# A change to a kernel

A Trainium2 kernel in raw Bass. Each change is traced through the code before it is run; then its result is given, and at the end why.

## The inputs

From the reference program:

~~~python
kernel_name = 'mk_early_fusion_embed_d1_tok_img256_r4_3d9cda'
~~~

The reference program's inputs, by name, type and shape:

~~~text
x: float32 [8, 3, 224, 224]
x_txt: int32 [8, 77]
L0_tok_ln1_g: float32 [192]
L0_tok_ln1_b: float32 [192]
L0_tok_W1: float32 [192, 64]
L0_tok_b1: float32 [64]
L0_tok_ln2_g: float32 [64]
L0_tok_ln2_b: float32 [64]
L0_tok_Wp1: float32 [64, 64]
L0_tok_bp1: float32 [64]
L0_tok_lnp_g: float32 [64]
L0_tok_lnp_b: float32 [64]
L0_tok_Wp2: float32 [64, 64]
L0_tok_bp2: float32 [64]
L0_txt_tables: float32 [18, 1025, 64]
L0_attn_ln_gamma: float32 [64]
L0_attn_ln_beta: float32 [64]
L0_attn_W_qkv: float32 [768, 64]
L0_attn_W_gate: float32 [256, 64]
L0_attn_b_gate: float32 [256]
L0_attn_W_final: float32 [64, 256]
L0_attn_b_final: float32 [64]
L0_ffn_attention_mask: float32 [8, 1, 1, 1024]
L0_ffn_wr: float32 [64, 1]
L0_ffn_br: float32 [1]
L0_ffn_w1: float32 [64, 256]
L0_ffn_b1: float32 [256]
L0_ffn_w2: float32 [256, 64]
L0_ffn_b2: float32 [64]
~~~

## The kernel

This version passes the check below. Parts that the changes do not touch are left out, as marked.

~~~python
from contextlib import ExitStack
import numpy as np
import concourse.bass as bass
from concourse import mybir
from concourse.alu_op_type import AluOpType as ALU
F32 = mybir.dt.float32
BF16 = mybir.dt.bfloat16
I32 = mybir.dt.int32
ACT = mybir.ActivationFunctionType
AX = mybir.AxisListType
RMAX = bass.bass_isa.ReduceOp.max
B = 8
C, HW, PS = 3, 224, 8
GR = HW // PS
NI = GR * GR
L = 77
NU = NI + L
SEQ = 3 * NI + L
T = 7
PI, PT = NI // T, L // T
P = PI + PT
QW = GR // T
D = 64
# ... lines 24 to 26 left out
HQ = 4
# ... lines 28 to 30 left out
SIZES = range(3, 21)
NS = len(SIZES)
# ... lines 33 to 35 left out
KP = 96
BANK = 512
W4 = 4 * P
# ... lines 39 to 53 stand in the diff
    "first": body_jobs(True, False),
    "steady": body_jobs(True, True),
    "last": body_jobs(False, True),
    "epilogue": [j for s in sorted(FFN_JOBS) for j in FFN_JOBS[s]],
}
def slots_of(body):
    at = [(n - len(BODIES[body])) % SLOTS for n in range(len(BODIES[body]))]
# ... lines 61 to 77 left out
def build(nc, x, x_txt, p, out):
    ctx = ExitStack()
    with ctx:
        def sb(name, shape, dt=F32):
            return ctx.enter_context(nc.sbuf_tensor(name, shape, dt))
        def sem(name):
            return ctx.enter_context(nc.semaphore(name))
# ... lines 85 to 88 left out
        before = sb("before", [128, P])
# ... lines 90 to 130 left out
        x2 = sb("x2", [P, T, D])
        x2T = sb("x2T", [KP, NI])
        y2 = x2
# ... lines 134 to 138 left out
        uT = sb("uT", [KP, NU])
        nT = sb("nT", [KP, NU])
        qparts = sb("qparts", [128, 3, NU], BF16)
        kparts = sb("kparts", [128, 3, NU], BF16)
        rest = {k: sb(f"rest_{k}", [128, NU]) for k in "qk"}
        qs = [sb(f"qs{g}", [128, HQ, 2, NU], BF16) for g in range(2)]
        ks = [sb(f"ks{g}", [128, HQ, 2, NU], BF16) for g in range(2)]
        v = [sb(f"v{g}", [P, T, HQ * DH]) for g in range(2)]
        gate = [sb(f"gate{g}", [128, NU]) for g in range(2)]
        e_flat = sb("e_flat", [128, 2 * HQ * NU])
# ... lines 149 to 154 left out
        negmax = sb("negmax", [P, 2, HQ])
        s_all = sb("s_all", [P, 2, HQ])
        s_txt = sb("s_txt", [P, 2, HQ])
        den = sb("den", [P, 2, HQ])
        rden = sb("rden", [P, 2, HQ])
# ... lines 160 to 163 left out
        wT = sb("wT", [KP, NU])
# ... lines 165 to 192 left out
        ids_now_ready = sem("ids_now_ready")
        rows_in = sem("rows_in")
        text_ready = sem("text_ready")
# ... lines 196 to 201 stand in the diff
        silu_ready = sem("silu_ready")
        u_ready = sem("u_ready")
        n_ready = sem("n_ready")
        hub_ready = sem("hub_ready")
        q_top_ready = sem("q_top_ready")
        k_top_ready = sem("k_top_ready")
        q_mid_ready = sem("q_mid_ready")
        k_mid_ready = sem("k_mid_ready")
        q_parts_ready = sem("q_parts_ready")
        k_parts_ready = sem("k_parts_ready")
        q_placed = sem("q_placed")
        k_placed = sem("k_placed")
        negmax_ready = sem("negmax_ready")
# ... lines 215 to 221 left out
        gelu_ready = sem("gelu_ready")
# ... lines 223 to 228 left out
        def wait(eng, s, value):
            if not (isinstance(value, int) and value <= 0):
                eng.wait_ge(s, value)
        def settle(eng):
            eng.sem_inc(settled)
        class Job:
# ... lines 235 to 240 left out
            def wait_filled(self, eng):
                eng.wait_ge(filled[self.k], self.n + 1)
            def wait_drained(self, eng):
                eng.wait_ge(drained[self.k], self.n + 1)
            def fill(self, ins):
                ins.then_inc(filled[self.k], 1)
            def drain(self, ins):
                ins.then_inc(drained[self.k], 1)
# ... lines 249 to 254 left out
            def sync(self):
                if self.n:
                    self.eng.wait_ge(self.sem, self.n)
# ... lines 258 to 269 left out
        def pieces(n):
            return [(a, min(n, a + BANK)) for a in range(0, n, BANK)]
# ... lines 272 to 279 left out
        def _(sp):
# ... lines 281 to 318 left out
            sp.wait_ge(consts_ready, 1)
# ... lines 320 to 322 left out
            load_w(col[0:D, 7:8], p["L0_ffn_wr"], True)
            load_w(col[D:D + 1, 7:8], one(p["L0_ffn_br"]), True)
# ... lines 325 to 342 stand in the diff
                    load(h_all[PI:P, b, t, :], text[t:L:T, :], text_placed)
            def store(b):
                for c in range(3):
                    sp.wait_ge(out_ready, 3 * b + c + 1)
                    n = P if c == 2 else PI
                    load(out[b, c * NI:c * NI + n * T, :].rearrange("(p t) d -> p t d", t=T), o_c[c][0:n, :, :], stored)
            def prologue():
                sp.wait_ge(patches_normed, 1)
# ... lines 351 to 353 left out
            def iteration(body, b, nxt, prev):
                place_quad(b, 1, 2 * b + 1)
                if nxt:
                    sp.wait_ge(patches_normed, b + 2)
# ... lines 358 to 368 left out
        def _(pool):
# ... lines 370 to 391 left out
            step(pool.affine_select(out=images[:, :], in_=images[:, :], compare_op=ALU.is_gt, fill=0.0,
                                     base=PI, pattern=[[0, P]], channel_multiplier=-1))
            step(pool.affine_select(out=v_weight[:, :], in_=v_weight[:, :], compare_op=ALU.is_gt, fill=0.5,
# ... lines 395 to 404 stand in the diff
                        in_offset=bass.IndirectOffsetOnAxis(ap=ids_now[:, n:n + 1], axis=0)).then_inc(rows_in, 16)
            def finish_rstd(k, b, parts):
# ... lines 407 to 412 left out
            def make_hub(b):
# ... lines 414 to 416 left out
                pool.tensor_tensor(h_all[:, b, :, :], h_all[:, b, :, :],
                                   bf_rep[0:P, :].unsqueeze(1).to_broadcast([P, T, D]), ALU.add).then_inc(hub_ready, 1)
            def low_part(parts, k, mid_ready, parts_ready, turn):
                pool.wait_ge(mid_ready, turn + 1)
                pool.tensor_tensor(parts[:, 2, :], rest[k][:, :], parts[:, 1, :], ALU.subtract).then_inc(parts_ready, 1)
            def low_parts(turn):
                low_part(qparts, "q", q_mid_ready, q_parts_ready, turn)
                low_part(kparts, "k", k_mid_ready, k_parts_ready, turn)
            def make_base(b):
                pool.wait_ge(w_ready, b + 1)
                wait(pool, out_ready, 3 * b)
                pool.tensor_tensor(base[:, :, :], h2[:, :, :], w[:, :, :], ALU.add).then_inc(base_ready, 1)
# ... lines 429 to 439 left out
            def finish(body, c, b):
                pool.wait_ge(take_ready, b + 1)
                Job(body, "C5", c).wait_drained(pool)
                wait(pool, stored, 48 * b)
                for k in range(3):
                    if k:
                        pool.wait_ge(out_ready, 3 * b + k)
                    else:
                        wait(pool, out_ready, 3 * b)
                    chain(pool.tensor_tensor(o_c[k][:, :, :], ys[:, :, :],
                                             take[:, k, :].unsqueeze(2).to_broadcast([P, T, D]), ALU.mult))
                    chain.sync()
# ... lines 452 to 458 stand in the diff
                finish_rstd("n", 0, P)
                make_hub(0)
# ... lines 461 to 479 stand in the diff
                    finish_rstd("u", b + 1, P)
                    finish_rstd("n", b + 1, P)
                if prev:
# ... lines 483 to 498 left out
        def _(act):
            chain = Chain(act, "act_chain")
            def copy(dst, src, **kw):
                return act.activation(dst, src, ACT.Copy, **kw)
            def evict(body, name, b, dst, rows_, parts):
                j = Job(body, name, b)
                j.wait_filled(act)
                j.drain(fold(copy, dst, j.tile, rows_, parts))
            def prepare_weights():
# ... lines 508 to 535 left out
                j.drain(copy(wqkv[D:D + 1, INNER:3 * INNER], j.tile[0:1, INNER:3 * INNER]))
                j = Job("prologue", "W7", 0)
                j.wait_filled(act)
                j.drain(copy(ids[:, :, :], j.tile[0:L, 0:NS * B].rearrange("p (n b) -> p n b", n=NS)))
            def evict_patches(body, b):
                for k, name in enumerate(("A1", "A2")):
                    evict(body, name, b, pnT[0:FC, k, :], FC, PI)
            def silu(body, b):
                j = Job(body, "A6", b)
                j.wait_filled(act)
                j.drain(fold(lambda o, i: act.activation(o, i, ACT.Identity, scale=col[0:D, 2:3], bias=col[0:D, 3:4]),
                             zT[:, :], j.tile, D, PI))
                j.wait_drained(act)
                act.activation(x3T[0:D, :], zT[:, :], ACT.Tanh, scale=0.5).then_inc(silu_in_ready, 1)
            def evict_tokens(body, b, dst_b):
# ... lines 551 to 563 stand in the diff
                j.drain(act.activation(v[g][:, :, :], j.tile[0:P, 0:T * HQ * DH].rearrange("p (t n) -> p t n", t=T),
                                       ACT.Copy, scale=v_weight[0:P, :]))
            def gates(body, b, g):
# ... lines 567 to 578 stand in the diff
                act.wait_ge((q_parts_ready, k_parts_ready)[g], turn)
                j.drain(copy(hz[g][:, :], j.tile[:, 0:NU]))
            def gelu_tanh(b, g):
                act.wait_ge(gelu_arg_ready, 2 * b + g + 1)
                act.activation(hT[g][:, :], hT[g][:, :], ACT.Tanh, scale=0.7978845608028654).then_inc(gelu_tanh_ready, 1)
            def evict_route(body, c, b):
                j = Job(body, "C2", c)
                j.wait_filled(act)
                wait(act, cand_ready, b)
                j.drain(copy(route[:, :], j.tile[0:P, 0:NU]))
# ... lines 589 to 595 stand in the diff
                evict("prologue", "A9", 0, nT[0:D, :], D, P)
                top_parts("prologue", 0, 0, 0)
                evict_values("prologue", 0, 0)
                gates("prologue", 0, 0)
# ... lines 600 to 640 stand in the diff
                evict_route(body, b, b)
                gelu_z(body, b, 0, 2 * b + 2)
                gelu_z(body, b, 1, 2 * b + 2)
                gelu_tanh(b, 0)
# ... lines 645 to 647 left out
        def _(dve):
            chain = Chain(dve, "dve_chain")
            def stats(k, b, src, parts):
# ... lines 651 to 658 left out
            def normalize(k, b, dst, src, parts):
# ... lines 660 to 667 left out
            def patch_stats(b):
                dve.wait_ge(patches_in, 16 * QW * C * (b + 1))
                stats("p", b, patch_tile, PI)
# ... lines 671 to 685 stand in the diff
                                         op0=ALU.add, op1=ALU.mult).then_inc(silu_ready, 1)
            def pick_ids(b):
                wait(dve, rows_in, 16 * NS * b)
                dve.tensor_copy(ids_now[:, :], ids[:, :, b]).then_inc(ids_now_ready, 1)
            def sum_text(b):
                dve.wait_ge(rows_in, 16 * NS * (b + 1))
                wait(dve, text_placed, 16 * T * b)
                chain(dve.tensor_reduce(out=text[:, :], in_=rows[:, :, :].rearrange("p n d -> p d n"), axis=AX.X, op=ALU.add))
                chain.sync()
                dve.tensor_scalar(text[:, :], text[:, :], 1.0 / (NS + 1), None, ALU.mult).then_inc(text_ready, 1)
            def u_stats(body, c, b):
                Job(body, "A7", c).wait_drained(dve)
                dve.wait_ge(text_placed, 16 * T * (b + 1))
                stats("u", b, lambda t: h_all[:, b, t, :], P)
            def u_norm(b):
                wait(dve, hub_ready, b)
                normalize("u", b, lambda t: u[:, t, :], lambda t: h_all[:, b, t, :], P).then_inc(u_ready, 1)
            def n_stats(b):
                dve.wait_ge(u_ready, b + 1)
# ... lines 705 to 736 stand in the diff
            def gate_output(b, g):
                dve.wait_ge(av_done, b * STEPS + T * (g + 1))
                dve.scalar_tensor_tensor(out=og[g][:, :], in0=gate[g][:, :], scalar=1.0, in1=o_acc[:, 0:NU],
                                         op0=ALU.add, op1=ALU.mult).then_inc(o_drained, 1)
            def add_residual(body, c, b):
# ... lines 742 to 744 left out
                wait(dve, base_ready, b)
                j.drain(dve.tensor_tensor(h2[:, :, :], j.tile[0:P, 0:T * D].rearrange("p (t d) -> p t d", t=T),
                                          h_all[:, b, :, :], ALU.add))
            def w_stats(body, c, b):
                Job(body, "F", c).wait_drained(dve)
                stats("w", b, lambda t: h2[:, t, :], P)
            def w_norm(b):
                normalize("w", b, lambda t: w[:, t, :], lambda t: h2[:, t, :], P).then_inc(w_ready, 1)
            def own_route(body, c):
# ... lines 754 to 757 left out
            def count_above(tiles):
                for t in tiles:
                    chain.sync()
                    chain(dve.tensor_scalar(cmp[:, :], route[:, :], w_tok[:, t:t + 1], 0.0, ALU.is_gt, ALU.add,
                                            accum_out=cnt_all[:, t:t + 1]))
                    chain.sync()
                    chain(dve.tensor_reduce(out=cnt_txt[:, t:t + 1],
                                            in_=cmp[:, :].rearrange("p (t q) -> p t q", t=T)[:, :, PI:P],
                                            axis=AX.XY, op=ALU.add))
            def candidates(b):
# ... lines 768 to 777 left out
            def tied_tokens(b):
# ... lines 779 to 783 left out
            def selection(body, c, b):
# ... lines 785 to 805 left out
            def gelu_product(b, g):
                dve.wait_ge(gelu_tanh_ready, 2 * b + g + 1)
                dve.scalar_tensor_tensor(out=hT[g][:, :], in0=hT[g][:, :], scalar=1.0, in1=hz[g][:, :],
                                         op0=ALU.add, op1=ALU.mult).then_inc(gelu_ready, 1)
# ... lines 810 to 815 left out
            def hash_text():
# ... lines 817 to 832 left out
                for k in range(2, SIZES[-1] + 1):
                    now, last = k % 2, (k + 1) % 2
# ... lines 835 to 852 left out
            def bias_rows():
# ... lines 854 to 856 left out
                j.drain(dve.tensor_tensor(w1[FC:FC + 1, 1, :], j.tile[0:1, 0:D], row[0:1, 0:D], ALU.add))
                j = Job("prologue", "W6", 0)
                j.wait_filled(dve)
                j.drain(dve.tensor_tensor(wp1[D:D + 1, :], j.tile[0:1, 0:D], row[0:1, D:2 * D], ALU.add))
            def prologue():
                patch_stats(0)
                hash_text()
                patch_norm(0)
# ... lines 865 to 950 stand in the diff
                w_norm(b)
                own_route(body, b)
                count_above(range(T))
                candidates(b)
# ... lines 955 to 961 left out
        def _(pe):
            def job(body, name, c):
                j = Job(body, name, c)
                j.wait_free(pe)
                return j
# ... lines 967 to 1015 left out
            def patch_transposes(body, c, b):
                pe.wait_ge(patches_normed, b + 1)
                for k, name in enumerate(("A1", "A2")):
                    transposes(job(body, name, c), lambda t: pn[:, t, k * FC:(k + 1) * FC], PI, FC)
# ... lines 1020 to 1040 stand in the diff
                if g == 0:
                    Job(body, "A9", c).wait_drained(pe)
                for i, name in enumerate("qk"):
                    a = i * INNER + g * 128
                    project(job(body, f"{name}{g}", c), 128, wqkv[:, a:a + 128], nT)
            def values_gates(body, c, g):
                j = job(body, f"v{g}", c)
                a = 2 * INNER + g * 128
                for t in range(T):
                    ins = pe.matmul(j.tile[0:P, t * 128:(t + 1) * 128], nT[:, t * P:(t + 1) * P], wqkv[:, a:a + 128],
# ... lines 1051 to 1069 stand in the diff
                if t == 0:
                    wait(pe, o_drained, 2 * b + s // T)
                for a, z in pieces(NU):
                    for h in range(HQ):
# ... lines 1074 to 1077 left out
            def output_projection(body, c, b):
                pe.wait_ge(o_drained, 2 * (b + 1))
                token_major(job(body, "F", c), P, [(og[g][:, :], wfinal[:, g, :]) for g in range(2)])
            def w_transposes(body, c, b):
                pe.wait_ge(w_ready, b + 1)
                transposes(job(body, "C1", c), lambda t: w[:, t, :], P, D)
            def routing(body, c):
                Job(body, "C1", c).wait_drained(pe)
                project(job(body, "C2", c), P, wroute[:, :], wT)
            def hidden(body, c, g):
                project(job(body, f"C{3 + g}", c), 128, wh[:, g * 128:(g + 1) * 128], wT)
            def route_transposes(body, c):
                Job(body, "C2", c).wait_drained(pe)
# ... lines 1091 to 1095 left out
            def ffn_out(body, c, b):
                pe.wait_ge(gelu_ready, 2 * (b + 1))
                token_major(job(body, "C5", c), P, [(hT[g][:, :], wy[:, g, :]) for g in range(2)])
            def count_ties(body, c, b):
                pe.wait_ge(tied_ready, b + 1)
                j = job(body, "C6", c)
                pe.matmul(j.tile[0:P, 0:1], before[0:P, :], tied_sum[:, :], start=True, stop=True)
                j.fill(pe.matmul(j.tile[0:P, 1:2], images[0:P, :], tied_sum[:, :], start=True, stop=True))
            def prologue():
# ... lines 1105 to 1159 stand in the diff
                        attend(b - 1, STEPS - 1)
            def epilogue(body, b):
                attend(b, STEPS - 1)
# ... lines 1163 to 1190 left out
~~~

## The check

Each version is built for the chip and then run in the instruction-level simulator with its race detector on. The run must end, and the outputs must be finite and agree with the reference within bounds. A version can fail by a data race, a semaphore race, a deadlock, NaN or inf, wrong values, a read of memory that it has not written, or a refusal by the build. The simulator fills memory that was never written with NaN and refuses most reads of bytes that still belong to an earlier tile. The race detector takes semaphore waits and drains, with what follows from them, as order. Queue order serves between TensorE's matmuls and transposes, except in the row-tile case below; on another engine it does not order a compute instruction's write after an earlier compute instruction's read, whatever the distance. It also counts as data races, when nothing orders them, two engines on one PSUM bank and 32-partition quadrant, reads included; two matmuls from different row tiles of one tiling mode into one bank and quadrant; and two Pool instructions in which different Q7 cores both read or both write the same 16 partitions, the cores being counted from each operand's start partition. A wait on an engine's compute instruction covers its earlier compute instructions. Most reads of SBUF or PSUM bytes last written under another tensor's name are refused, padding included.

## Change 1, to the kernel above

~~~diff
--- before.py
+++ after.py
@@ -39,15 +39,18 @@
 SLOTS = 3
 STEPS = 2 * T
 PARTS = [((0, 0), (0, 2)), ((0, 1), (1, 2)), ((1, 0), (2, 0)), ((1, 1), (2, 1))]
-PATCH_JOBS = {2: ["A1", "A2"], 3: ["A3"], 4: ["A4"], 5: ["A5"], 6: ["A6"], 7: ["A7"], 9: ["A8", "A9"],
-              10: ["q0", "k0"], 11: ["v0", "g0"]}
-OWN_JOBS = {0: ["q1", "k1"], 2: ["v1", "g1"]}
-FFN_JOBS = {2: ["F"], 4: ["C1"], 5: ["C2"], 6: ["C3", "C2b"], 7: ["C4"], 10: ["C5"], 11: ["C6"]}
+PATCH_JOBS = {(1, 1): ["A1", "A2"], (2, 0): ["A3"], (3, 3): ["A4"], (4, 2): ["A5"], (6, 1): ["A6"], (7, 2): ["A7"],
+              (9, 2): ["A8"], (10, 1): ["A9"], (11, 0): ["q0", "k0"], (11, 3): ["v0", "g0"]}
+OWN_JOBS = {(0, 1): ["q1", "k1"], (3, 0): ["v1", "g1"]}
+FFN_JOBS = {(1, 3): ["F"], (4, 0): ["C1"], (5, 0): ["C2"], (5, 1): ["C3"], (6, 0): ["C2b"], (7, 0): ["C4"],
+            (10, 2): ["C5"], (11, 1): ["C6"]}
 def body_jobs(nxt, prev):
     names = []
     for s in range(STEPS):
-        names += [f"s{s}.{h}" for h in range(HQ)]
-        names += (FFN_JOBS.get(s, []) if prev else []) + OWN_JOBS.get(s, []) + (PATCH_JOBS.get(s, []) if nxt else [])
+        for h in range(HQ):
+            at = (s, h)
+            names += [f"s{s}.{h}"]
+            names += (FFN_JOBS.get(at, []) if prev else []) + OWN_JOBS.get(at, []) + (PATCH_JOBS.get(at, []) if nxt else [])
     return names
 BODIES = {
     "prologue": ["W1", "W2", "W3", "W4", "W5", "W6", "W7"] + [j for s in sorted(PATCH_JOBS) for j in PATCH_JOBS[s]],
@@ -196,6 +199,8 @@
         text_placed = sem("text_placed")
         patches_in = sem("patches_in")
         patches_normed = sem("patches_normed")
+        x_normed = sem("x_normed")
+        y_normed = sem("y_normed")
         var_ready = {k: sem(f"var_ready_{k}") for k in mv}
         rstd_ready = {k: sem(f"rstd_ready_{k}") for k in mv}
         silu_in_ready = sem("silu_in_ready")
@@ -325,18 +330,22 @@
             load_w(wh[0:D, :], p["L0_ffn_w1"])
             load_w(wh[D:D + 1, :], one(p["L0_ffn_b1"]))
             assert count[0] == NW + 7
-            def place(parts, dst, side, s):
+            def place(parts, dst, side, blocks, s):
                 for h in range(HQ):
-                    for r, passes in enumerate(PARTS):
-                        i, j = passes[0][side], passes[1][side]
+                    for r in blocks:
+                        i, j = PARTS[r][0][side], PARTS[r][1][side]
                         src = parts[DH * h:DH * h + DH, i:j + 1:max(j - i, 1), :] if j > i else \
                             parts[DH * h:DH * h + DH, i:i + 1, :].to_broadcast([DH, 2, NU])
                         load(dst[DH * r:DH * r + DH, h, :, :], src, s)
             def place_quad(b, g, turn):
+                sp.wait_ge(q_mid_ready, turn + 1)
+                place(qparts, qs[g], 0, (0, 1), q_placed)
+                sp.wait_ge(k_mid_ready, turn + 1)
+                place(kparts, ks[g], 1, (2, 3), k_placed)
                 sp.wait_ge(q_parts_ready, turn + 1)
-                place(qparts, qs[g], 0, q_placed)
+                place(qparts, qs[g], 0, (2, 3), q_placed)
                 sp.wait_ge(k_parts_ready, turn + 1)
-                place(kparts, ks[g], 1, k_placed)
+                place(kparts, ks[g], 1, (0, 1), k_placed)
             def place_text(b):
                 sp.wait_ge(text_ready, b + 1)
                 for t in range(T):
@@ -395,10 +404,10 @@
                                      base=PI, pattern=[[0, 1]], channel_multiplier=-1))
             pool.memset(ys[:, :, :], 0.0).then_inc(consts_ready, 1)
             pool.wait_ge(consts_ready, 1)
-            def gather(b):
+            def gather(b, sizes):
                 pool.wait_ge(ids_now_ready, b + 1)
                 settle(pool)
-                for n in range(NS):
+                for n in sizes:
                     pool.indirect_dma_start(
                         out=rows[:, n, :], out_offset=None,
                         in_=p["L0_txt_tables"].rearrange("n r d -> (n r) d"),
@@ -452,7 +461,7 @@
                     pool.tensor_tensor(o_c[k][:, :, :], o_c[k][:, :, :], base[:, :, :], ALU.add).then_inc(out_ready, 1)
             def prologue():
                 finish_rstd("p", 0, PI)
-                gather(0)
+                gather(0, range(NS))
                 finish_rstd("x", 0, PI)
                 finish_rstd("y", 0, PI)
                 finish_rstd("u", 0, P)
@@ -461,19 +470,19 @@
                 low_parts(0)
             def iteration(body, b, nxt, prev):
                 chain.restart()
-                low_parts(2 * b + 1)
                 if nxt:
-                    gather(b + 1)
                     finish_rstd("p", b + 1, PI)
+                    gather(b + 1, range(0, NS // 2))
                 if prev:
                     finish_rstd("w", b - 1, P)
                 if nxt:
                     finish_rstd("x", b + 1, PI)
-                if prev:
-                    make_base(b - 1)
+                    gather(b + 1, range(NS // 2, NS))
+                low_parts(2 * b + 1)
                 if nxt:
                     finish_rstd("y", b + 1, PI)
                 if prev:
+                    make_base(b - 1)
                     gelu_arg(body, b, 0)
                     gelu_arg(body, b, 1)
                 if nxt:
@@ -551,13 +560,21 @@
                 j = Job(body, "A7", b)
                 j.wait_filled(act)
                 j.drain(copy(h_all[0:PI, dst_b, :, :], j.tile[0:PI, 0:T * D].rearrange("p (t d) -> p t d", t=T)))
+            def evict_embedded(body, name, b):
+                j = Job(body, name, b)
+                j.wait_filled(act)
+                j.drain(copy(x2[0:PI, :, :], j.tile[0:PI, 0:T * D].rearrange("p (t d) -> p t d", t=T)))
             def top_parts(body, b, g, turn):
-                for name, parts, placed, ready in ((f"q{g}", qparts, q_placed, q_top_ready),
-                                                   (f"k{g}", kparts, k_placed, k_top_ready)):
-                    j = Job(body, name, b)
+                jobs = [Job(body, f"{k}{g}", b) for k in "qk"]
+                for k, j, placed in zip("qk", jobs, (q_placed, k_placed)):
                     j.wait_filled(act)
                     wait(act, placed, 16 * HQ * len(PARTS) * turn)
-                    copy(parts[:, 0, :], j.tile[:, 0:NU]).then_inc(ready, 1)
+                    if g == 0:
+                        wait(act, gelu_ready, 2 * b)
+                    j.drain(copy(rest[k][:, :], j.tile[:, 0:NU]))
+                for k, j, parts, ready in zip("qk", jobs, (qparts, kparts), (q_top_ready, k_top_ready)):
+                    j.wait_drained(act)
+                    copy(parts[:, 0, :], rest[k][:, :]).then_inc(ready, 1)
             def evict_values(body, b, g):
                 j = Job(body, f"v{g}", b)
                 j.wait_filled(act)
@@ -567,12 +584,11 @@
                 j = Job(body, f"g{g}", b)
                 j.wait_filled(act)
                 j.drain(act.activation(gate[g][:, :], j.tile[:, 0:NU], ACT.Tanh, scale=0.5))
-            def exps(body, b, s):
-                for h in range(HQ):
-                    j = Job(body, f"s{s}.{h}", b)
-                    act.wait_ge(negmax_ready, (b * STEPS + s) * HQ + h + 1)
-                    j.drain(act.activation(e[:, s % 2, h, :, :], j.tile[0:P, 0:NU].rearrange("p (t q) -> p t q", t=T),
-                                           ACT.Exp, bias=negmax[:, s % 2, h:h + 1], accum_out=s_all[:, s % 2, h:h + 1]))
+            def exp_scores(body, b, s, h):
+                j = Job(body, f"s{s}.{h}", b)
+                act.wait_ge(negmax_ready, (b * STEPS + s) * HQ + h + 1)
+                j.drain(act.activation(e[:, s % 2, h, :, :], j.tile[0:P, 0:NU].rearrange("p (t q) -> p t q", t=T),
+                                       ACT.Exp, bias=negmax[:, s % 2, h:h + 1], accum_out=s_all[:, s % 2, h:h + 1]))
             def gelu_z(body, c, g, turn):
                 j = Job(body, f"C{3 + g}", c)
                 j.wait_filled(act)
@@ -589,7 +605,9 @@
             def prologue():
                 prepare_weights()
                 evict_patches("prologue", 0)
+                evict_embedded("prologue", "A3", 0)
                 evict("prologue", "A4", 0, x2T[0:D, :], D, PI)
+                evict_embedded("prologue", "A5", 0)
                 silu("prologue", 0)
                 evict_tokens("prologue", 0, 0)
                 evict("prologue", "A8", 0, uT[0:D, :], D, P)
@@ -600,41 +618,49 @@
             def iteration(body, b, nxt, prev):
                 chain.restart()
                 for s in range(STEPS):
-                    exps(body, b, s)
-                    if s == 0:
-                        top_parts(body, b, 1, 2 * b + 1)
-                    if s == 2:
-                        evict_values(body, b, 1)
-                        gates(body, b, 1)
-                    if prev:
-                        if s == 4:
-                            evict(body, "C1", b, wT[0:D, :], D, P)
-                        if s == 5:
-                            evict_route(body, b, b - 1)
-                        if s == 6:
-                            gelu_z(body, b, 0, 2 * b + 2)
-                        if s == 7:
-                            gelu_z(body, b, 1, 2 * b + 2)
-                        if s == 8:
-                            gelu_tanh(b - 1, 0)
-                            gelu_tanh(b - 1, 1)
-                    if nxt:
-                        if s == 2:
-                            evict_patches(body, b)
-                        if s == 4:
-                            evict(body, "A4", b, x2T[0:D, :], D, PI)
-                        if s == 6:
-                            silu(body, b)
-                        if s == 7:
-                            evict_tokens(body, b, b + 1)
-                        if s == 9:
-                            evict(body, "A8", b, uT[0:D, :], D, P)
-                            evict(body, "A9", b, nT[0:D, :], D, P)
-                        if s == 10:
-                            top_parts(body, b, 0, 2 * b + 2)
-                        if s == 11:
-                            evict_values(body, b, 0)
-                            gates(body, b, 0)
+                    for h in range(HQ):
+                        at = (s, h)
+                        exp_scores(body, b, s, h)
+                        if at == (0, 1):
+                            top_parts(body, b, 1, 2 * b + 1)
+                        if at == (3, 0):
+                            evict_values(body, b, 1)
+                            gates(body, b, 1)
+                        if prev:
+                            if at == (4, 0):
+                                evict(body, "C1", b, wT[0:D, :], D, P)
+                            if at == (5, 0):
+                                evict_route(body, b, b - 1)
+                            if at == (5, 1):
+                                gelu_z(body, b, 0, 2 * b + 2)
+                            if at == (7, 0):
+                                gelu_z(body, b, 1, 2 * b + 2)
+                            if at == (8, 2):
+                                gelu_tanh(b - 1, 0)
+                            if at == (8, 3):
+                                gelu_tanh(b - 1, 1)
+                        if nxt:
+                            if at == (1, 1):
+                                evict_patches(body, b)
+                            if at == (2, 0):
+                                evict_embedded(body, "A3", b)
+                            if at == (3, 3):
+                                evict(body, "A4", b, x2T[0:D, :], D, PI)
+                            if at == (4, 2):
+                                evict_embedded(body, "A5", b)
+                            if at == (6, 1):
+                                silu(body, b)
+                            if at == (7, 2):
+                                evict_tokens(body, b, b + 1)
+                            if at == (9, 2):
+                                evict(body, "A8", b, uT[0:D, :], D, P)
+                            if at == (10, 1):
+                                evict(body, "A9", b, nT[0:D, :], D, P)
+                            if at == (11, 0):
+                                top_parts(body, b, 0, 2 * b + 2)
+                            if at == (11, 3):
+                                evict_values(body, b, 0)
+                                gates(body, b, 0)
                 chain.restart()
             def epilogue(body, b):
                 evict(body, "C1", b, wT[0:D, :], D, P)
@@ -671,15 +697,11 @@
             def patch_norm(b):
                 normalize("p", b, lambda t: pn[:, t, :].rearrange("p (f x) -> p f x", x=PS), patch_tile, PI)\
                     .then_inc(patches_normed, 1)
-            def psum_tile(j, parts):
-                return lambda t: j.tile[0:parts, D * t:D * t + D]
-            def slot_stats(body, name, c, k, b):
-                j = Job(body, name, c)
-                j.wait_filled(dve)
-                stats(k, b, psum_tile(j, PI), PI)
-            def slot_norm(body, name, c, k, b, dst):
-                j = Job(body, name, c)
-                j.drain(normalize(k, b, lambda t: dst[0:PI, t, :], psum_tile(j, PI), PI))
+            def embedded_stats(body, name, c, k, b):
+                Job(body, name, c).wait_drained(dve)
+                stats(k, b, lambda t: x2[0:PI, t, :], PI)
+            def embedded_norm(k, b, normed):
+                normalize(k, b, lambda t: x2[0:PI, t, :], lambda t: x2[0:PI, t, :], PI).then_inc(normed, 1)
             def silu_product(b):
                 dve.wait_ge(silu_in_ready, b + 1)
                 dve.scalar_tensor_tensor(out=x3T[0:D, :], in0=x3T[0:D, :], scalar=1.0, in1=zT[:, :],
@@ -705,32 +727,34 @@
                 stats("n", b, lambda t: u[:, t, :], P)
             def n_norm(b):
                 normalize("n", b, lambda t: n2[:, t, :], lambda t: u[:, t, :], P).then_inc(n_ready, 1)
-            def mid_parts(body, c, g, turn):
-                for k, parts, top_ready, mid_ready in (("q", qparts, q_top_ready, q_mid_ready),
-                                                       ("k", kparts, k_top_ready, k_mid_ready)):
-                    j = Job(body, f"{k}{g}", c)
-                    dve.wait_ge(top_ready, turn + 1)
-                    j.drain(dve.tensor_tensor(rest[k][:, :], j.tile[:, 0:NU], parts[:, 0, :], ALU.subtract))
-                    j.wait_drained(dve)
-                    dve.tensor_copy(parts[:, 1, :], rest[k][:, :]).then_inc(mid_ready, 1)
-            def maxima(body, b, s):
-                for h in range(HQ):
-                    j = Job(body, f"s{s}.{h}", b)
-                    j.wait_filled(dve)
-                    dve.tensor_reduce(out=negmax[:, s % 2, h:h + 1], in_=j.tile[0:P, 0:NU], axis=AX.X, op=ALU.max,
-                                      negate=True).then_inc(negmax_ready, 1)
-            def scale_values(body, b, s):
-                g, t, r = s // T, s % T, s % 2
+            def mid_parts(k, turn):
+                parts, top_ready, mid_ready = {"q": (qparts, q_top_ready, q_mid_ready),
+                                               "k": (kparts, k_top_ready, k_mid_ready)}[k]
+                dve.wait_ge(top_ready, turn + 1)
+                chain(dve.tensor_tensor(rest[k][:, :], rest[k][:, :], parts[:, 0, :], ALU.subtract))
+                chain.sync()
+                dve.tensor_copy(parts[:, 1, :], rest[k][:, :]).then_inc(mid_ready, 1)
+            def maximum(body, b, s, h):
+                j = Job(body, f"s{s}.{h}", b)
+                j.wait_filled(dve)
+                dve.tensor_reduce(out=negmax[:, s % 2, h:h + 1], in_=j.tile[0:P, 0:NU], axis=AX.X, op=ALU.max,
+                                  negate=True).then_inc(negmax_ready, 1)
+            def text_sums(body, b, s):
                 if s == STEPS - 1:
                     dve.wait_ge(drained[SLOTS - 1], uses_before(body, SLOTS - 1, b))
                 else:
                     Job(body, f"s{s}.{HQ - 1}", b).wait_drained(dve)
-                chain(dve.tensor_reduce(out=s_txt[:, r, :], in_=e[:, r, :, :, PI:P], axis=AX.XY, op=ALU.add))
+                chain(dve.tensor_reduce(out=s_txt[:, s % 2, :], in_=e[:, s % 2, :, :, PI:P], axis=AX.XY, op=ALU.add))
+            def denominators(s):
+                r = s % 2
                 chain.sync()
                 chain(dve.scalar_tensor_tensor(out=den[:, r, :], in0=s_all[:, r, :], scalar=1.5, in1=s_txt[:, r, :],
                                                op0=ALU.mult, op1=ALU.subtract))
-                chain.sync()
-                chain(dve.reciprocal(rden[:, r, :], den[:, r, :]))
+            def reciprocals(s):
+                chain.sync()
+                chain(dve.reciprocal(rden[:, s % 2, :], den[:, s % 2, :]))
+            def scale_values(s):
+                g, t, r = s // T, s % T, s % 2
                 chain.sync()
                 dve.tensor_tensor(vs[:, r, :, :], v[g][:, t, :].rearrange("p (h d) -> p h d", h=HQ),
                                   rden[:, r, :].unsqueeze(2).to_broadcast([P, HQ, DH]), ALU.mult).then_inc(vs_ready, 1)
@@ -865,86 +889,102 @@
                 bias_rows()
                 Job("prologue", "W7", 0).wait_drained(dve)
                 pick_ids(0)
-                slot_stats("prologue", "A3", 0, "x", 0)
-                slot_norm("prologue", "A3", 0, "x", 0, x2)
-                slot_stats("prologue", "A5", 0, "y", 0)
-                slot_norm("prologue", "A5", 0, "y", 0, y2)
+                embedded_stats("prologue", "A3", 0, "x", 0)
+                embedded_norm("x", 0, x_normed)
+                embedded_stats("prologue", "A5", 0, "y", 0)
+                embedded_norm("y", 0, y_normed)
                 silu_product(0)
                 sum_text(0)
                 u_stats("prologue", 0, 0)
                 u_norm(0)
                 n_stats(0)
                 n_norm(0)
-                mid_parts("prologue", 0, 0, 0)
+                mid_parts("q", 0)
+                mid_parts("k", 0)
             def iteration(body, b, nxt, prev):
                 chain.restart()
                 for s in range(STEPS):
-                    if nxt:
-                        if s == 1:
-                            patch_stats(b + 1)
-                        if s == 4:
-                            slot_norm(body, "A3", b, "x", b + 1, x2)
-                        if s == 6:
-                            slot_norm(body, "A5", b, "y", b + 1, y2)
-                        if s == 7:
-                            silu_product(b + 1)
-                        if s == 8:
-                            u_stats(body, b, b + 1)
-                        if s == 9:
-                            n_norm(b + 1)
-                    maxima(body, b, s)
-                    if s:
-                        scale_values(body, b, s - 1)
-                    elif prev:
-                        scale_values(body, b, STEPS - 1)
-                    if s == 0:
-                        mid_parts(body, b, 1, 2 * b + 1)
+                    last = (b, s - 1) if s else (b - 1, STEPS - 1) if prev else None
+                    for h in range(HQ):
+                        at = (s, h)
+                        maximum(body, b, s, h)
+                        if last:
+                            if h == 0:
+                                text_sums(body, *last)
+                            if h == 1:
+                                denominators(last[1])
                         if nxt:
-                            pick_ids(b + 1)
-                    if s == 1:
+                            if at == (0, 0):
+                                patch_stats(b + 1)
+                            if at == (0, 3):
+                                patch_norm(b + 1)
+                                pick_ids(b + 1)
+                            if at == (2, 2):
+                                embedded_stats(body, "A3", b, "x", b + 1)
+                            if at == (3, 0):
+                                embedded_norm("x", b + 1, x_normed)
+                            if at == (5, 0):
+                                embedded_stats(body, "A5", b, "y", b + 1)
+                            if at == (5, 2):
+                                embedded_norm("y", b + 1, y_normed)
+                            if at == (5, 3):
+                                sum_text(b + 1)
+                            if at == (7, 0):
+                                silu_product(b + 1)
+                            if at == (8, 1):
+                                u_stats(body, b, b + 1)
+                            if at == (8, 3):
+                                u_norm(b + 1)
+                            if at == (9, 0):
+                                n_stats(b + 1)
+                            if at == (9, 2):
+                                n_norm(b + 1)
+                            if at == (11, 2):
+                                mid_parts("q", 2 * b + 2)
+                            if at == (11, 3):
+                                mid_parts("k", 2 * b + 2)
+                        if at == (1, 1):
+                            mid_parts("q", 2 * b + 1)
+                        if at == (1, 2):
+                            mid_parts("k", 2 * b + 1)
+                        if at == (8, 0):
+                            gate_output(b, 0)
                         if prev:
-                            gate_output(b - 1, 1)
-                        if nxt:
-                            patch_norm(b + 1)
-                    if s == 7:
-                        gate_output(b, 0)
-                    if prev:
-                        if s == 2:
-                            add_residual(body, b, b - 1)
-                            w_stats(body, b, b - 1)
-                        if s == 3:
-                            w_norm(b - 1)
-                        if s == 6:
-                            own_route(body, b)
-                            count_above(range(0, 2))
-                        if s == 7:
-                            count_above(range(2, 5))
-                        if s == 8:
-                            count_above(range(5, 7))
-                            candidates(b - 1)
-                        if s == 9:
-                            gelu_product(b - 1, 0)
-                            gelu_product(b - 1, 1)
-                        if s == 10:
-                            tied_tokens(b - 1)
-                            ffn_output(body, b, b - 1)
-                        if s == 11:
-                            selection(body, b, b - 1)
-                    if nxt:
-                        if s == 3:
-                            slot_stats(body, "A3", b, "x", b + 1)
-                        if s == 4:
-                            sum_text(b + 1)
-                        if s == 5:
-                            slot_stats(body, "A5", b, "y", b + 1)
-                        if s == 8:
-                            u_norm(b + 1)
-                            n_stats(b + 1)
-                        if s == 10:
-                            mid_parts(body, b, 0, 2 * b + 2)
+                            if at == (1, 0):
+                                gate_output(b - 1, 1)
+                            if at == (1, 3):
+                                add_residual(body, b, b - 1)
+                            if at == (2, 1):
+                                w_stats(body, b, b - 1)
+                            if at == (3, 1):
+                                w_norm(b - 1)
+                            if at == (6, 0):
+                                own_route(body, b)
+                            if (6, 1) <= at <= (7, 3):
+                                count_above(range(4 * s + h - 25, 4 * s + h - 24))
+                            if at == (8, 2):
+                                candidates(b - 1)
+                            if at == (9, 1):
+                                gelu_product(b - 1, 0)
+                            if at == (9, 3):
+                                gelu_product(b - 1, 1)
+                            if at == (10, 1):
+                                tied_tokens(b - 1)
+                            if at == (10, 2):
+                                ffn_output(body, b, b - 1)
+                            if at == (11, 1):
+                                selection(body, b, b - 1)
+                        if last:
+                            if h == 1:
+                                reciprocals(last[1])
+                            if h == 2:
+                                scale_values(last[1])
                 chain.restart()
             def epilogue(body, b):
-                scale_values(body, b, STEPS - 1)
+                text_sums(body, b, STEPS - 1)
+                denominators(STEPS - 1)
+                reciprocals(STEPS - 1)
+                scale_values(STEPS - 1)
                 gate_output(b, 1)
                 add_residual(body, b, b)
                 w_stats(body, b, b)
@@ -1020,21 +1060,22 @@
             def embed(body, c):
                 Job(body, "A2", c).wait_drained(pe)
                 token_major(job(body, "A3", c), PI, [(pnT[0:FC, 0, :], w1[0:FC, 0, :]), (pnT[:, 1, :], w1[:, 1, :])])
-            def x2_transposes(body, c):
-                Job(body, "A3", c).wait_drained(pe)
+            def x2_transposes(body, c, b):
+                pe.wait_ge(x_normed, b + 1)
                 transposes(job(body, "A4", c), lambda t: x2[0:PI, t, :], PI, D)
             def pool_in(body, c):
                 Job(body, "A4", c).wait_drained(pe)
                 token_major(job(body, "A5", c), PI, [(x2T[:, :], wp1[:, :])])
-            def y2_transposes(body, c):
-                Job(body, "A5", c).wait_drained(pe)
+            def y2_transposes(body, c, b):
+                pe.wait_ge(y_normed, b + 1)
                 transposes(job(body, "A6", c), lambda t: y2[0:PI, t, :], PI, D)
             def pool_out(body, c, b):
                 pe.wait_ge(silu_ready, b + 1)
                 token_major(job(body, "A7", c), PI, [(x3T[:, :], wp2[:, :])])
-            def token_transposes(body, c, b):
+            def u_transposes(body, c, b):
                 pe.wait_ge(u_ready, b + 1)
                 transposes(job(body, "A8", c), lambda t: u[:, t, :], P, D)
+            def n_transposes(body, c, b):
                 pe.wait_ge(n_ready, b + 1)
                 transposes(job(body, "A9", c), lambda t: n2[:, t, :], P, D)
             def queries_keys(body, c, g):
@@ -1051,19 +1092,18 @@
                                     start=True, stop=True)
                 j.fill(ins)
                 project(job(body, f"g{g}", c), 128, wgate[:, g * 128:(g + 1) * 128], uT)
-            def scores(body, b, s):
+            def scores(body, b, s, h):
                 g, t = s // T, s % T
-                if t == 0:
+                if t == 0 and h == 0:
                     turn = 2 * b + g + 1
                     pe.wait_ge(q_placed, 16 * HQ * len(PARTS) * turn)
                     pe.wait_ge(k_placed, 16 * HQ * len(PARTS) * turn)
-                for h in range(HQ):
-                    j = job(body, f"s{s}.{h}", b)
-                    for r in range(2):
-                        for a, z in pieces(NU):
-                            ins = pe.matmul(j.tile[0:P, a:z], qs[g][:, h, r, t * P:(t + 1) * P], ks[g][:, h, r, a:z],
-                                            start=(r == 0), stop=(r == 1))
-                    j.fill(ins)
+                j = job(body, f"s{s}.{h}", b)
+                for r in range(2):
+                    for a, z in pieces(NU):
+                        ins = pe.matmul(j.tile[0:P, a:z], qs[g][:, h, r, t * P:(t + 1) * P], ks[g][:, h, r, a:z],
+                                        start=(r == 0), stop=(r == 1))
+                j.fill(ins)
             def attend(b, s):
                 t, r = s % T, s % 2
                 pe.wait_ge(vs_ready, b * STEPS + s + 1)
@@ -1105,55 +1145,61 @@
                 weight_jobs()
                 patch_transposes("prologue", 0, 0)
                 embed("prologue", 0)
-                x2_transposes("prologue", 0)
+                x2_transposes("prologue", 0, 0)
                 pool_in("prologue", 0)
-                y2_transposes("prologue", 0)
+                y2_transposes("prologue", 0, 0)
                 pool_out("prologue", 0, 0)
-                token_transposes("prologue", 0, 0)
+                u_transposes("prologue", 0, 0)
+                n_transposes("prologue", 0, 0)
                 queries_keys("prologue", 0, 0)
                 values_gates("prologue", 0, 0)
             def iteration(body, b, nxt, prev):
                 for s in range(STEPS):
-                    scores(body, b, s)
-                    if s == 0:
-                        queries_keys(body, b, 1)
-                    if s == 2:
+                    for h in range(HQ):
+                        at = (s, h)
+                        scores(body, b, s, h)
                         if prev:
-                            output_projection(body, b, b - 1)
-                        values_gates(body, b, 1)
-                    if prev:
-                        if s == 4:
-                            w_transposes(body, b, b - 1)
-                        if s == 5:
-                            routing(body, b)
-                        if s == 6:
-                            hidden(body, b, 0)
-                            route_transposes(body, b)
-                        if s == 7:
-                            hidden(body, b, 1)
-                        if s == 10:
-                            ffn_out(body, b, b - 1)
-                        if s == 11:
-                            count_ties(body, b, b - 1)
-                    if nxt:
-                        if s == 2:
-                            patch_transposes(body, b, b + 1)
-                        if s == 3:
-                            embed(body, b)
-                        if s == 4:
-                            x2_transposes(body, b)
-                        if s == 5:
-                            pool_in(body, b)
-                        if s == 6:
-                            y2_transposes(body, b)
-                        if s == 7:
-                            pool_out(body, b, b + 1)
-                        if s == 9:
-                            token_transposes(body, b, b + 1)
-                        if s == 10:
-                            queries_keys(body, b, 0)
-                        if s == 11:
-                            values_gates(body, b, 0)
+                            if at == (1, 3):
+                                output_projection(body, b, b - 1)
+                            if at == (4, 0):
+                                w_transposes(body, b, b - 1)
+                            if at == (5, 0):
+                                routing(body, b)
+                            if at == (5, 1):
+                                hidden(body, b, 0)
+                            if at == (6, 0):
+                                route_transposes(body, b)
+                            if at == (7, 0):
+                                hidden(body, b, 1)
+                            if at == (10, 2):
+                                ffn_out(body, b, b - 1)
+                            if at == (11, 1):
+                                count_ties(body, b, b - 1)
+                        if at == (0, 1):
+                            queries_keys(body, b, 1)
+                        if at == (3, 0):
+                            values_gates(body, b, 1)
+                        if nxt:
+                            if at == (1, 1):
+                                patch_transposes(body, b, b + 1)
+                            if at == (2, 0):
+                                embed(body, b)
+                            if at == (3, 3):
+                                x2_transposes(body, b, b + 1)
+                            if at == (4, 2):
+                                pool_in(body, b)
+                            if at == (6, 1):
+                                y2_transposes(body, b, b + 1)
+                            if at == (7, 2):
+                                pool_out(body, b, b + 1)
+                            if at == (9, 2):
+                                u_transposes(body, b, b + 1)
+                            if at == (10, 1):
+                                n_transposes(body, b, b + 1)
+                            if at == (11, 0):
+                                queries_keys(body, b, 0)
+                            if at == (11, 3):
+                                values_gates(body, b, 0)
                     if s:
                         attend(b, s - 1)
                     elif prev:
~~~

### Trace

1. Hunks in order.
- Job tables: keys become (s, h), and the PSUM slot order is now per head.
- New semaphores `x_normed` and `y_normed`.
- `place`/`place_quad`: placement split by PARTS blocks, waiting on `*_mid_ready`, then `*_parts_ready`; touches `qs`, `ks`.
- `gather(b, sizes)`: two halves; Pool order changed, `low_parts` and `make_base` later.
- ScalarE: new `evict_embedded` (PSUM to `x2`); `top_parts` copies PSUM to `rest`, drains, then writes part 0; new `gelu_ready` wait; `exp_scores` per head.
- VectorE: `embedded_stats/norm` in place on `x2`; `mid_parts` in place on `rest`; `scale_values` split in four; new schedule.
- TensorE: waits on `x_normed`/`y_normed`; A8 and A9 split; `scores` per head; new schedule.

2. Does every engine meet the jobs in list order? Steady list: (0,1) q1 k1; (1,1) A1 A2; (1,3) F; (2,0) A3; (3,0) v1 g1; (3,3) A4; (4,0) C1; (4,2) A5; (5,0) C2; (5,1) C3; (6,0) C2b; (6,1) A6; (7,0) C4; (7,2) A7; (9,2) A8; (10,1) A9; (10,2) C5; (11,0) q0 k0; (11,1) C6; (11,3) v0 g0. TensorE and ScalarE use the same positions. Sorted tuple keys keep the prologue and epilogue lists as before.

3. Placement blocks. Q side: r=0 reads part 0 broadcast, r=1 reads parts (0,1), r=2 reads (1,2), r=3 reads (1,2). K side: r=0 reads (0,2), r=1 reads (1,2), r=2 reads part 0, r=3 reads part 1. Q (0,1) and K (2,3) need no part 2, so `*_mid_ready` suffices. DMAs per turn remain 4 × 4, giving 256 per turn, equal to `16 * HQ * len(PARTS)`. Turn+1's DMAs follow ScalarE's `wait(act, placed, 256 * turn)`, so counts from two turns do not mix.

4. `hz` against the parts. `gelu_z` waits on `parts_ready >= 2b+2`, which suggests `hz` shares bytes with `rest`; the declaration is left out. `top_parts(g=0)` in body b waits `gelu_ready >= 2b`, the two products of b−1, issued at (9,1) and (9,3). At g=1, ScalarE writes `rest` after `placed >= 256(2b+1)`, which follows Pool's `low_part` through SP. Both writes are ordered.

5. Gather halves. `rows_in` reaches 16·18 = 288 per batch either way; `pick_ids` and `sum_text` keep their counts. The second `settle(pool)` increments `settled`.

6. Cycle through Pool? Pool order: rstd p, gather, rstd w, rstd x, gather, `low_parts(2b+1)`, rstd y, `make_base`, `gelu_arg`. VectorE supplies p at (0,0), ids at (0,3), mid at (1,1)/(1,2), w at (2,1), x at (2,2), y at (5,0). ScalarE `gelu_z` at (5,1) needs `low_parts`, which needs only step-2 work. TensorE needs `q_placed` at (7,0). Everything points forward.

7. Slot cycles. At (10,2), VectorE `ffn_output` drains C5; TensorE `ffn_out` needs `gelu_ready` from (9,3). At (1,3), `add_residual` needs F, which needs `gate_output(b-1,1)` at (1,0), which needs `attend(b-1,13)` at the end of step 0, fed by `scale_values` at (0,2). `attend(b,7)` at the end of step 8 needs `gate_output(b,0)` at (8,0). TensorE (9,2) needs `u_ready` from (8,3), and (10,1) needs `n_ready` from (9,2). q0 and k0 are now drained by ScalarE at (11,0). No cycle appears in these printed lines.

8. `x2` writes. `evict_embedded("A5")` follows TensorE `pool_in`, which waits A4 drained, so the A4 transposes have finished reading. `evict_embedded("A3")` of the next body follows the A6 transposes by TensorE queue order through `wait_filled`. The norm's writes are covered by `x_normed`/`y_normed` through those same TensorE waits. In-place `normalize` per tile t rests on lines left out.

9. `text_sums(body, *last)` arguments. For s ≥ 1, `last = (b, s-1)`, as before. At s = 0 with prev, `last = (b - 1, STEPS - 1)`. The old call was `scale_values(body, b, STEPS - 1)`, with b unchanged. The wait line is
`dve.wait_ge(drained[SLOTS - 1], uses_before(body, SLOTS - 1, b))`.
`slots_of` sets `at = (n - len) % SLOTS`, so the last job of every body is in slot 2. In `first`, `steady` and `last` that job is s13.3, since no extra job sits at step 13. With `body` the current body, the wait therefore means "all slot-2 uses before this body instance", the last being the previous body's s13.3 exp. The epilogue still passes b unchanged. `uses_before` itself is left out.

10. Trips of that wait. The body name stays while the counter drops by one. For steady body b, `uses_before("steady", 2, b-1)` counts uses before instance b−1, one whole steady body short. Steady has 56 + 4 + 13 + 8 = 81 jobs, 27 in slot 2, so the target is 27 below the needed value for b = 2..6 and is long met. For b = 1 the argument is 0 for a body whose first instance is b = 1. For "last" at b = 7 the effect depends on the left-out function. In the middle trips the wait gives no order on s13.3.

11. Does another line order the read? `text_sums` reads `e[:, 1, :, :, PI:P]`, written by ScalarE `exp_scores(b-1, 13, h)`. Just before it, `maximum(body, b, 0, 0)` waits s0.0 filled. Steady length 81 puts s0.0 in slot 0, whose previous user is s13.1 (s13.3 is slot 2, s13.2 slot 1). TensorE `wait_free` therefore covers the exps of heads 0 and 1 only. TensorE's last `attend(b-1, 12)` waits `vs_ready`, which covers s12.3. `chain.restart()` is left out; it is a per-engine chain. The exps of heads 2 and 3 at step 13 write `e` with nothing ordering them before this reduce. The bytes are shared between ScalarE's write and VectorE's read.

12. `denominators(13)` at (0,1) reads `s_all[:, 1, :]`. `maximum(0,1)` covers s13.2 through slot 1, yet head 3's `accum_out` remains unordered, a second instance of the same gap.

13. Is the lowered target also a semaphore race? The wait is on a value passed long ago, and VectorE has already waited higher values of `drained[2]` in the previous body. It is met trivially rather than by competing increments.

14. Other VectorE moves. `text_sums` at h = 0 overwrites `s_txt[r]`, read by `denominators` two steps earlier; later `chain.sync()` calls on later chained instructions cover it. `count_above` runs 4s+h−25 from 0 at (6,1) to 6 at (7,3), all seven tiles. `negmax[r,h]` is rewritten two steps after its exp, and slot reuse covers that. No new buffers are added.

15. Weighing. The deadlock questions closed on printed lines. The changed argument at the body boundary removes the only wait between ScalarE's last two exps and VectorE's read of `e`, independent of timing, in the steady trips. The remaining doubt is the unseen `uses_before`. The forecast is a data race on `e` at `text_sums` at step (0,0) of a steady body.

Verdict before the run: it fails with a data race (chance of passing: 13 in 100).

### Result

The version failed with a data race.

~~~text
RaceCondition: Single-core race (core 0)
READ(e_flat) without proper synchronization with prior op WRITE(e_flat) which is Activation instruction #120, but this READ is only synchronized with Activation instructions through #119.
Prior Instruction I-1271 : ACT Activation wait:S[negmax_ready]>=55 out=[dt.float32@e_flat_set+5166:[[6888, 123], [1, 861]], dt.float32@s_all_set+6:[[8, 123], [1, 1]]] in=[dt.float32@slot1_set:[[1024, 123], [1, 861]], dt.float32@negmax_set+6:[[8, 123], [1, 1]], 1, 0] func=ActivationFunctionType.Exp  update:S[slot1_drained]++1
Current Instruction I-2590 : DVE TensorReduce wait:S[slot2_drained]>=R[DVE_tmp_2587] out=[dt.float32@s_txt_set+4:[[8, 123], [1, 4]]] in=[dt.float32@e_flat_set+3556:[[6888, 123], [861, 4], [123, 7], [1, 11]]] op=AluOpType.add axis=AxisListType.XY  update:S[dve_chain]++1
~~~

## Trying a fix

Steps 9 to 11 found this. `negmax_ready` at 55 is 13 × 4 + 2 + 1, hence s13.2 of batch 0 in slot 1; the `slot2_drained` wait is the one in `text_sums`. Restoring `b` in `last` raises its target and covers s13.3 and everything ScalarE ran before it.

~~~diff
--- before.py
+++ after.py
@@ -905,5 +905,5 @@
                 chain.restart()
                 for s in range(STEPS):
-                    last = (b, s - 1) if s else (b - 1, STEPS - 1) if prev else None
+                    last = (b, s - 1) if s else (b, STEPS - 1) if prev else None
                     for h in range(HQ):
                         at = (s, h)
~~~

The boundary wait again counts slot-2 uses up to the current body, so s13.3 and the exps before it precede the reads of `e` and `s_all`. Only `text_sums` uses the first entry of `last`, and ScalarE needs nothing later from VectorE to reach s13.3, so no deadlock appears. The risk is another fault in the large reordering that this early race hid, likely in lines left out. Chance of passing: 85 in 100.

The patched version passed the check.

The run confirms that restoring `b` in `last` clears the reported race and that the check finds no second fault behind it; the patched version was not run on a chip. The patch cures the fault and gives up nothing the change set out to do. What the forecast says the target counts, slot-2 uses up to the current body, rests on the left-out `uses_before`. The epilogue already passed `b`, so no other place needs mending.

## Why change 1 failed

A wait orders a read after a write only if its target counts that write's increment, or one that is itself ordered after the write, directly or through waits on other engines. Before the change, `scale_values(body, b, STEPS - 1)` gave this wait the current counter, and that protected the reduce. The change passed `b - 1` at the boundary, so in a steady body the target stopped short of the last exps of the body before, and the other waits there reach only as far as s13.1. The Trainium skill, "Trainium Architecture — The Big Picture", states that engines synchronize only through semaphores, so on a chip the reduce could read stale values of `e` for heads 2 and 3.

The trace in hindsight. Steps 9 and 11 decided it, and they hold. Steps 9 and 10 rested on the left-out `uses_before`, and step 10 left b = 1 open; the message settles that the race is already met there, against an exp of body 0. Steps 4, 5 and 8 also rested on left-out lines, and the patched version keeps that code, so the check accepts it. Step 12's gap on `s_all` was not reported; the restored wait comes before `denominators` on VectorE, so the patched version lacks it.

To carry over. When a helper that computes a semaphore target from `(body, b)` is called through a new tuple or split function, compare each argument with the old call at the body boundary. A counter lowered by one can make the wait trivially met.
